# A change to a kernel

A Trainium2 kernel in raw Bass. Each change is traced through the code before it is run; then its result is given, and at the end why.

## The inputs

From the reference program:

~~~python
kernel_name = 'mk_early_fusion_d2_tok_img1024_r4_8a9f63'
~~~

The reference program's inputs, by name, type and shape:

~~~text
x: float32 [32, 3, 96, 96]
txt: float32 [32, 32, 256]
L0_tok_W: float32 [256, 768]
L0_tok_b: float32 [256]
L0_attn_Wq: float32 [256, 256]
L0_attn_bq: float32 [256]
L0_attn_Wk: float32 [256, 256]
L0_attn_bk: float32 [256]
L0_attn_Wv: float32 [256, 256]
L0_attn_bv: float32 [256]
L0_attn_Wo: float32 [256, 256]
L0_attn_bo: float32 [256]
L0_ffn_router_w: float32 [64, 256]
L0_ffn_e_bias: float32 [64]
L0_ffn_Wg: float32 [64, 256, 128]
L0_ffn_Wu: float32 [64, 256, 128]
L0_ffn_Wd: float32 [64, 128, 256]
L0_ffn_SWg: float32 [256, 256]
L0_ffn_SWu: float32 [256, 256]
L0_ffn_SWd: float32 [256, 256]
L1_attn_W_A: float32 [16, 256]
L1_attn_W_V: float32 [256, 256]
L1_attn_W_O: float32 [256, 256]
L1_attn_b_O: float32 [256]
L1_ffn_W1: float32 [8, 256, 1024]
L1_ffn_b1: float32 [8, 1024]
L1_ffn_W2: float32 [8, 1024, 256]
L1_ffn_b2: float32 [8, 256]
L1_ffn_Wr: float32 [256, 8]
L1_ffn_br: float32 [8]
~~~

## The kernel

This version passes the check below. Parts that the changes do not touch are left out, as marked.

~~~python
import concourse.bass as bass
from concourse import mybir
from contextlib import ExitStack
import numpy as np
P = 128
D = 256
DC = D // P
B = 32
NPATCH = 36
NTXT = 32
S = NPATCH + NTXT
T = B * S
NT = T // P
PIN = 768
PC = PIN // P
H = 16
HD = D // H
HC = H // DC
# ... lines 19 to 21 left out
E0, K0, I0 = 64, 8, 128
G0, KG = 8, 4
SCALE0 = 2.5
REPLACED = -3e38
E1, F1 = 8, 1024
# ... lines 27 to 47 left out
NDFT = 2 * S - 1
NF = S
# ... lines 50 to 66 left out
def constants():
    f = np.arange(NF)[None, :]
    j = np.arange(S)[:, None]
    turn = 2 * np.pi * (f * j % NDFT) / NDFT
# ... lines 71 to 107 left out
def early_fusion(nc, a, out, upto=99):
    ctx = ExitStack()
    with ctx:
        k = {}
        def sb(name, shape, dt=fp32, stack=ctx):
            return stack.enter_context(nc.sbuf_tensor(name, shape, dt))
# ... lines 114 to 116 left out
        _, at = constants()
# ... lines 118 to 123 left out
        _, w2, b1, b2 = late_weights
# ... lines 125 to 152 left out
def embed_and_norm(nc, a, k):
# ... lines 154 to 157 left out
    BATCHES = list(zip([0] + ENDS[:-1], ENDS))
    with ExitStack() as st:
# ... lines 160 to 182 left out
        with nc.Block() as block:
# ... lines 184 to 200 left out
            def _(act):
# ... lines 202 to 215 left out
                def root(i):
                    lo, hi = BATCHES[i]
                    act.wait_ge(measured, hi)
                    nc.scalar.activation(std[:, lo:hi], mv[:, lo:hi, 1], ACT.Sqrt, bias=eps[:, 0:1]).then_inc(rooted, 1)
                def move_turned(i):
                    for t in range(*BATCHES[i]):
                        act.wait_ge(turned_back, t + 1)
                        nc.scalar.activation(xT[:, :, t * P:(t + 1) * P],
                                             pn[:, t % 3, 0:D].rearrange("p (c n) -> p c n", c=DC),
                                             ACT.Copy).then_inc(turn_moved, 1)
# ... lines 226 to 240 left out
            def _(pe):
# ... lines 242 to 255 left out
                def turn(i):
                    pe.wait_ge(moved, (i + 1) * DC)
                    for t in range(*BATCHES[i]):
                        if t >= 3:
                            pe.wait_ge(placed, t - 2)
                        for c in range(DC):
                            mm = nc.tensor.transpose(pt[:, t % 3, c * P:(c + 1) * P],
                                                     hflat[:, c, t * P:(t + 1) * P], ident)
                        mm.then_inc(turned, 1)
# ... lines 265 to 283 left out
            def _(dve):
                for i in range(NB):
                    lo, hi = BATCHES[i]
# ... lines 287 to 303 left out
def window_attention(nc, a, k, m, aT, wo):
# ... lines 305 to 308 left out
    TILE = 2 * HD
    BANK = HC // 2 * TILE + HD
    def head_cols(c, m):
        bank = 2 * c + m // (HC // 2)
        first = bank * BANK - bank % 2 * HD + m % (HC // 2) * TILE
        return slice(first, first + TILE)
    with ExitStack() as st:
# ... lines 316 to 328 left out
        outs = sb("outs", [P, 2, S])
# ... lines 330 to 352 left out
        with nc.Block() as block:
# ... lines 354 to 395 left out
            def _(pe):
                def project(w, m, cols):
                    for c in range(DC):
                        mm = nc.tensor.matmul(pjob[:, 0:CB], w[:, c, m * P:(m + 1) * P], cols(c),
                                              start=(c == 0), stop=(c == DC - 1))
                    mm.then_inc(jobs_done, 1)
# ... lines 402 to 419 left out
                def turn(unit, slot4, slot2, first):
                    pe.wait_ge(exped, unit + 1)
                    if not first:
                        pe.wait_ge(turn_moved, unit)
                    for hd in range(HC):
                        mm = nc.tensor.transpose(pturn[0:S, hd // 4, (hd % 4) * S:(hd % 4 + 1) * S],
                                                 probs[:, slot4, hd, :], ident[0:S, 0:S])
                    mm.then_inc(turned, 1)
# ... lines 428 to 474 left out
            def _(dve):
                def add_bias(t):
                    nc.vector.tensor_tensor(h[:, t, :], h[:, t, :], bo[:, :], ALU.add).then_inc(biased, 1)
                def normalise(unit, slot, early=False):
                    dve.wait_ge(weighted, unit + 1)
                    nc.vector.reciprocal(invsum[:, slot, :], pout[:, S:2 * S]).then_inc(inverted, 1)
                    dve.wait_ge(inverted, unit + 1)
                    if not early:
                        dve.wait_ge(placed, unit - 1)
                    nc.vector.tensor_tensor(outs[:, slot, :], pout[:, 0:S], invsum[:, slot, :], ALU.mult)\
                        .then_inc(normalised, 1)
# ... lines 486 to 515 left out
            def _(act):
                scale = float(HD) ** -0.5
# ... lines 518 to 543 left out
                def move_turned(unit, slot):
                    act.wait_ge(turned, unit + 1)
                    nc.scalar.activation(four(probsT[:, slot, :, :]),
                                         pturn[0:S, :, 0:4 * S].rearrange("q g (m n) -> q g m n", n=S),
                                         ACT.Copy).then_inc(turn_moved, 1)
# ... lines 549 to 573 left out
def places(k, st, name, E, K, n_slots):
    sb = lambda n, s, d=fp32: k["sb"](f"{name}_{n}", s, d, st)
    return dict(
# ... lines 577 to 579 left out
        before_b=sb("before_b", [P, P], bf16),
# ... lines 581 to 631 left out
def part_experts_1(nc, k, link, r, counted):
# ... lines 633 to 639 left out
    full, half = r["full_below"][:, :], r["half_below"][:, :]
# ... lines 641 to 646 left out
    for lo, hi in HOT_PARTS:
# ... lines 648 to 654 left out
    for part, (lo, hi) in enumerate(HOT_PARTS):
# ... lines 656 to 660 left out
def count_places(nc, dve, link, r, pcount, ptotal, beyond, ranks_ready, totals_ready):
# ... lines 662 to 680 left out
    for t0, n, ap in banks(pcount, E):
        last = vt(r["rank"][:, t0:t0 + n, :], ap, wide(r["base"], n), ALU.add)
# ... lines 683 to 687 left out
    for t in range(NT):
        last = nc.vector.max(r["slot8"][:, t, :], r["rank"][:, t, :])
# ... lines 690 to 696 left out
def part_experts(nc, k, link, r, counted):
# ... lines 698 to 706 left out
    full, half = r["full_below"][:, :], r["half_below"][:, :]
# ... lines 708 to 722 left out
def attention_and_mixture_0(nc, a, k):
    with ExitStack() as st:
# ... lines 725 to 732 left out
        with ExitStack() as js:
# ... lines 734 to 738 left out
            aT = jb("aT", [P, DC, T])
# ... lines 740 to 746 left out
def join_and_route(nc, k, m, r, aT, wo):
# ... lines 748 to 752 left out
    BATCHES = [(0, 2), (2, 6), (6, 10), (10, 14), (14, NT)]
    batch_of = {t: n for n, (lo, hi) in enumerate(BATCHES) for t in range(lo, hi)}
    with ExitStack() as rs:
# ... lines 756 to 787 left out
        with nc.Block() as block:
# ... lines 789 to 795 left out
            def _(pool):
                nc.gpsimd.memset(eps[:, :], EPS).then_inc(eps_set, 1)
                nc.gpsimd.tensor_copy(r["before_b"][:, :], k["const"]("before")).then_inc(set_up, 1)
# ... lines 799 to 803 left out
                for t in range(SHARED_EARLY):
# ... lines 805 to 807 left out
                    nc.gpsimd.tensor_tensor(hid[:, t % 2, :], gate_act[:, t % 2, :], up_sb[:, t % 2, :],
                                            ALU.mult).then_inc(hid_ready, 1)
# ... lines 810 to 818 left out
                nc.gpsimd.tensor_tensor(coef[:, :, :], score[:, :, :], r["chosen"][:, :, :], ALU.mult).then_inc(weighed, 1)
            @block.scalar
            def _(act):
# ... lines 822 to 826 left out
                for n, (lo, hi) in enumerate(BATCHES):
                    act.wait_ge(measured, hi)
                    nc.scalar.activation(std[:, lo:hi], mv[:, lo:hi, 1], ACT.Sqrt, bias=eps[:, 0:1]).then_inc(rooted, 1)
                    for t in range(lo, hi):
                        act.wait_ge(turned, t + 1)
                        nc.scalar.activation(xT[:, :, t * P:(t + 1) * P],
                                             pturn[:, t % 2, 0:D].rearrange("p (c n) -> p c n", c=DC),
                                             ACT.Copy).then_inc(turn_moved, 1)
                for n in range(3):
                    score_bank(n)
                def move_down(t):
# ... lines 838 to 840 left out
                    nc.scalar.activation(down_sb[:, t % 2, :], pdown[:, t % 2, 0:D], ACT.Copy).then_inc(down_moved, 1)
                for t in range(SHARED_EARLY):
# ... lines 843 to 846 left out
                    nc.scalar.activation(up_sb[:, t % 2, :], pup[:, t % 2, D:2 * D], ACT.Copy).then_inc(up_moved, 1)
# ... lines 848 to 852 left out
            def _(pe):
                def project(t):
                    if t >= 2:
                        pe.wait_ge(added, t - 1)
                    for c in range(DC):
                        mm = nc.tensor.matmul(pproj[:, t % 2, 0:D], aT[:, c, t * P:(t + 1) * P], wo[:, c, :],
                                              start=(c == 0), stop=(c == DC - 1))
                    mm.then_inc(projected, 1)
                def turn(t):
                    pe.wait_ge(normed, t + 1)
                    if t >= 2:
                        pe.wait_ge(turn_moved, t - 1)
                    for c in range(DC):
                        mm = nc.tensor.transpose(pturn[:, t % 2, c * P:(c + 1) * P], xn[:, t, c * P:(c + 1) * P], ident)
                    mm.then_inc(turned, 1)
# ... lines 868 to 889 left out
                        nc.tensor.matmul(pcount[:, t0 // 8, 0:n * E0], r["before_b"][:, :],
                                         chosen_b[:, t0:t0 + n, :].rearrange("p t e -> p (t e)"), start=True, stop=False)
                def counts_of_bank(bank):
                    for u in range(7):
                        t, n = bank * 8 + u, 7 - u
                        last = bank == 0 and u == 6
# ... lines 896 to 913 left out
                pe.wait_ge(added, NT)
# ... lines 915 to 937 left out
            def _(dve):
                def add(t):
                    dve.wait_ge(projected, t + 1)
                    nc.vector.tensor_tensor(h[:, t, :], h[:, t, :], pproj[:, t % 2, 0:D], ALU.add).then_inc(added, 1)
                def state(t):
                    dve.wait_ge(added, t + 1)
                    nc.vector.bn_stats(stats[:, t, :], h[:, t, :]).then_inc(stated, 1)
                def measure(t):
                    dve.wait_ge(stated, t + 1)
                    nc.vector.bn_aggr(mv[:, t, :], stats[:, t, :]).then_inc(measured, 1)
                def normalise(n):
                    lo, hi = BATCHES[n]
                    dve.wait_ge(rooted, n + 1)
                    nc.vector.reciprocal(rstd[:, lo:hi], std[:, lo:hi]).then_inc(inverted, 1)
                    dve.wait_ge(measured, hi)
                    dve.wait_ge(inverted, n + 1)
                    for t in range(lo, hi):
                        nc.vector.tensor_scalar(xn[:, t, :], h[:, t, :], mv[:, t, 0:1], rstd[:, t:t + 1],
                                                ALU.subtract, ALU.mult).then_inc(normed, 1)
# ... lines 957 to 1000 left out
                for t in range(NT):
                    last = nc.vector.max(best8[:, t, :], biased[:, t, :])
                link(last)
                for t in range(NT):
                    last = nc.vector.match_replace(r["rank"][:, t, :], best8[:, t, :], biased[:, t, :], REPLACED)
# ... lines 1006 to 1053 left out
        for kk in range(K0):
# ... lines 1055 to 1057 left out
def expert_tiles_0(nc, a, k, ids, tile_expert_row, x_rows, y_rows, r, coef, wt):
# ... lines 1059 to 1074 left out
    with ExitStack() as es:
# ... lines 1076 to 1088 left out
        (indexed, gathers, turned, turn_moved, up_done, gated, hid_ready, down_done, down_moved, late_in, weighed) = sems(
# ... lines 1090 to 1093 left out
        with nc.Block() as block:
# ... lines 1095 to 1101 left out
            def _(sp):
# ... lines 1103 to 1114 left out
                sp.dma_start(late["b_o"][:, :], a["b_o"].broadcast_to([P, D])).then_inc(late_in, 16)
                sp.dma_start(late["br"][:, :], a["br"].broadcast_to([P, E1])).then_inc(late_in, 16)
# ... lines 1117 to 1145 left out
            def _(pe):
                def turn(n, s, bank):
                    pe.wait_ge(x_in[s], (n + 1) * 16)
                    for c in range(DC):
                        mm = nc.tensor.transpose(pturn[:, bank, c * P:(c + 1) * P], x[:, s, c * P:(c + 1) * P], ident)
                    mm.then_inc(turned, 1)
                def up(j, s, rnd, bank):
# ... lines 1153 to 1157 left out
                    for side, (lane, _) in enumerate(sides):
                        for m in range(2):
                            for c in range(DC):
                                at = c * P + side * wide
                                for rows in range(0, P, wide):
                                    first = (m * DC + c) * I0 + rows
# ... lines 1164 to 1194 left out
            def _(act):
                def move_turned(j, s, bank):
                    act.wait_ge(turned, j + 1)
                    nc.scalar.activation(xt[:, s, :], pturn[:, bank, 0:D], ACT.Copy).then_inc(turn_moved, 1)
# ... lines 1199 to 1221 left out
            def _(dve):
                def multiply(j, s, bank):
                    dve.wait_ge(gated, j + 1)
                    nc.vector.tensor_tensor(hid[:, s, :], gate[:, s, :], pup[:, bank, P:2 * P], ALU.mult)\
                        .then_inc(hid_ready, 1)
# ... lines 1227 to 1231 left out
                def choice_norm(part):
                    if part:
                        dve.wait_ge(weighed, part)
# ... lines 1235 to 1245 left out
                def choice_part(t, part):
                    dve.wait_ge(weighed, 4 + 3 * t + part)
# ... lines 1248 to 1276 left out
                for j in (SLOTS0 - 2, SLOTS0 - 1):
                    multiply(j, j % R, j % 3)
                    move_down(False, j - 2, (j - 2) % R, ROUNDS - 1)
                for j in (SLOTS0 - 2, SLOTS0 - 1):
                    move_down(False, j, j % R, ROUNDS - 1)
def roll_layer(nc, a, k, r, wt, y_rows, shared_up, shared_down):
    h, xn, xT, late, logit1 = k["h"], k["xn"], k["xT"], k["late"], k["logit1"]
    x_rows = k["x_rows_1"]
# ... lines 1285 to 1306 stand in the diff
        for kind, ts in (("in", tiles_in(i - 1)), ("out", tiles_out(i - 3))):
            turns += [(kind, t) for t in ts]
            if ts:
                batches.append((kind, ts[0]))
    turn_at = {key: n for n, key in enumerate(turns)}
    batch_at = {key: n for n, key in enumerate(batches)}
    with ExitStack() as st:
        sb = lambda n, s, d=fp32: k["sb"](f"rl_{n}", s, d, st)
        idx = sb("idx", [P, NT * K0], u32)
        y = sb("y", [P, YR, K0, D])
# ... lines 1317 to 1319 left out
        z = sb("z", [H, GI, S])
        zpeak, zsum = sb("zpeak", [H, GI]), sb("zsum", [H, GI])
        zt = sb("zt", [S, GI, H])
        zf = sb("zf", [NF, 2, 2, GI, H])
        v = sb("v", [S, 2, GI, D])
        term = sb("term", [NF, 2, 4, 2 * D])
        aT = xT
        x4 = sb("x4", [P, 3, D])
        pz = st.enter_context(nc.psum_tensor("rl_pz", [P, 512], fp32))
        po = st.enter_context(nc.psum_tensor("rl_po", [P, 512], fp32))
        pt = st.enter_context(nc.psum_tensor("rl_pt", [P, 512], fp32))
# ... lines 1331 to 1337 stand in the diff
            nc, k, "rl", "indexed set_up added in_measured out_measured logged rooted scaled normed turned turn_moved z_done "
            "z_moved z_shifted exped z_normed z_turned zt_moved zf_done zf_moved v_done v_moved forwarded terms "
            "inverted out_moved projected proj_added logits rows_out chain")
        sh_up, sh_gated, sh_hid, sh_down, sh_added = sems(nc, k, "rl", "sh_up sh_gated sh_hid sh_down sh_added")
        SHARED = list(range(SHARED_EARLY, NT))
        LATE = len(SHARED)
        sh_gate, sh_hidden = x4[:, 0, :], x4[:, 1:3, :]
        sh_pdown = [pr[:, 0, :], pv[:, 0, :]]
        y_in = ring_sems(nc, k, "rl_y_in", YR)
        weights_in, = sems(nc, k, "rl", "weights_in")
        w1, w2, _, _ = k["late_weights"]
        with nc.Block() as block:
# ... lines 1350 to 1356 stand in the diff
                    for t in tiles_out(g):
                        sp.wait_ge(normed, turn_at["out", t] + 1)
                        sp.dma_start(x_rows[t * P:(t + 1) * P, :], xn[:, t, :]).then_inc(rows_out, 16)
                        sp.dma_start(k["h_rows_1"][t * P:(t + 1) * P, 0:D], h[:, t, :]).then_inc(rows_out, 16)
                sp.wait_ge(rows_out, 2 * NT * 16)
                sp.wait_ge(weights_in, 64)
            @block.gpsimd
            def _(pool):
# ... lines 1365 to 1390 stand in the diff
                        paced.append((sh_up, n + 1))
                    if n >= 2:
                        paced.append((sh_down, n - 1))
                for t in range(NT):
                    if t >= YR:
                        pool.wait_ge(added, (t - YR + 1) * K0)
                    for kk in range(K0):
# ... lines 1398 to 1409 stand in the diff
            @block.tensor
            def _(pe):
                def turn(kind, t):
                    n = turn_at[kind, t]
                    pe.wait_ge(normed, n + 1)
                    if n:
                        pe.wait_ge(turn_moved, n)
                    for c in range(DC):
                        mm = nc.tensor.transpose(pt[:, c * P:(c + 1) * P], xn[:, t, c * P:(c + 1) * P], ident)
                    mm.then_inc(turned, 1)
                def mix_logits(g):
                    pe.wait_ge(turn_moved, turn_at["in", tiles_in(g)[-1]] + 1)
                    if g:
                        pe.wait_ge(zf_moved, g)
                    for c in range(DC):
# ... lines 1425 to 1446 stand in the diff
                    for b in range(GI):
                        mm = nc.tensor.transpose(pz[0:S, b * H:(b + 1) * H], z[:, b, :], ident[0:H, 0:H])
                    mm.then_inc(z_turned, 1)
                def forward_mix(g):
                    pe.wait_ge(zt_moved, g + 1)
                    for part in range(2):
# ... lines 1453 to 1498 stand in the diff
                    for c in range(DC):
                        mm = nc.tensor.matmul(plog[:, t * E1:(t + 1) * E1], x4[:, t % 3, c * P:(c + 1) * P],
                                              late["wr"][:, c, :], start=(c == 0), stop=(c == DC - 1))
                    mm.then_inc(logits, 1)
                def shared_first(n):
# ... lines 1504 to 1506 left out
                    for f in range(4):
                        for c in range(DC):
                            mm = nc.tensor.matmul(pf[:, n % 3, f * P:(f + 1) * P], shared_up[:, c, f * P:(f + 1) * P],
# ... lines 1510 to 1519 left out
                for n in range(LATE + 2):
                    if n < LATE:
                        shared_first(n)
# ... lines 1523 to 1590 stand in the diff
                    if g:
# ... lines 1592 to 1602 stand in the diff
                    nc.scalar.activation(std[:, which, a:z], mv[:, which, a:z, 1], ACT.Ln, bias=eps[:, 0:1])\
                        .then_inc(logged, 1)
                    act.wait_ge(logged, batch_at[kind, ts[0]] + 1)
                    nc.scalar.activation(rstd[:, which, a:z], std[:, which, a:z], ACT.Exp, scale=-0.5).then_inc(rooted, 1)
                def normalise(kind, ts):
                    which = int(kind == "out")
                    act.wait_ge(scaled, batch_at[kind, ts[0]] + 1)
                    for t in ts:
                        nc.scalar.activation(xn[:, t, :], h[:, t, :], ACT.Identity, bias=shift[:, which, t:t + 1],
                                             scale=rstd[:, which, t:t + 1]).then_inc(normed, 1)
                def move_turned(kind, t):
                    act.wait_ge(turned, turn_at[kind, t] + 1)
                    if kind == "in":
                        nc.scalar.activation(xT[:, :, t * P:(t + 1) * P], pt[:, 0:D].rearrange("p (c n) -> p c n", c=DC),
                                             ACT.Copy).then_inc(turn_moved, 1)
                    else:
                        if t >= 3:
                            act.wait_ge(logits, t - 2)
                        nc.scalar.activation(x4[:, t % 3, :], pt[:, 0:D], ACT.Copy).then_inc(turn_moved, 1)
# ... lines 1622 to 1624 left out
                def move_mix_turned(g):
                    act.wait_ge(z_turned, g + 1)
                    nc.scalar.activation(zt[:, :, :].rearrange("s b m -> s (b m)"), pz[0:S, 0:GI * H], ACT.Copy)\
                        .then_inc(zt_moved, 1)
# ... lines 1629 to 1635 stand in the diff
                    act.wait_ge(sh_up, n + 1)
                    if n:
                        act.wait_ge(sh_hid, n)
                    nc.scalar.activation(sh_gate, pf[:, n % 3, 0:D], ACT.Silu).then_inc(sh_gated, 1)
                act.wait_ge(set_up, 1)
                tables = mybir.InstLoadActFuncSet(name=nc.get_next_instruction_name(), engine=mybir.EngineType.Activation,
                                                  act_func_set_id=LN_EXP_SET, ins=[], outs=[])
                nc.scalar.add_instruction(tables)
                for i in range(STEPS):
# ... lines 1645 to 1677 stand in the diff
            @block.vector
            def _(dve):
                done = [0]
                def link(ins):
# ... lines 1682 to 1695 stand in the diff
                    nc.vector.bn_aggr(mv[:, which, t, :], stats[:, which, t, :])\
                        .then_inc(out_measured if which else in_measured, 1)
                def scale(kind, ts):
                    which, a, z = int(kind == "out"), ts[0], ts[-1] + 1
                    dve.wait_ge(rooted, batch_at[kind, a] + 1)
                    dve.wait_ge(out_measured if which else in_measured, z)
                    nc.vector.scalar_tensor_tensor(shift[:, which, a:z], mv[:, which, a:z, 0], -1.0, rstd[:, which, a:z],
                                                   ALU.mult, ALU.mult).then_inc(scaled, 1)
                def mix_shift(g):
                    dve.wait_ge(z_moved, g + 1)
                    link(nc.vector.tensor_reduce(zpeak[:, :], z[:, :, :], AX.X, ALU.max))
                    nc.vector.tensor_tensor(z[:, :, :], z[:, :, :], zpeak[:, :].unsqueeze(2).broadcast_to([H, GI, S]),
                                            ALU.subtract).then_inc(z_shifted, 1)
                def mix_norm(g):
                    dve.wait_ge(exped, g + 1)
                    link(nc.vector.tensor_reduce(zsum[:, :], z[:, :, :], AX.X, ALU.add))
# ... lines 1712 to 1735 stand in the diff
                    if n >= 2:
                        dve.wait_ge(sh_down, n - 1)
                    nc.vector.tensor_tensor(sh_hidden[:, n % 2, :], sh_gate, pf[:, n % 3, D:2 * D], ALU.mult).then_inc(sh_hid, 1)
# ... lines 1739 to 1742 left out
                def shared(first, last):
                    for n in range(first, last):
                        if n < LATE:
                            shared_hidden(n)
                        if 0 <= n - 2 < LATE:
                            shared_add(n - 2)
                for i in range(STEPS):
                    g1, g2, g3 = i - 1, i - 2, i - 3
                    has1, has2 = 0 <= g1 < NG, 0 <= g2 < NG
# ... lines 1752 to 1789 stand in the diff
def mixture_1(nc, a, k):
    h = k["h"]
    with ExitStack() as st:
# ... lines 1793 to 1797 left out
        r = dict(E=E1, K=1, n_slots=SLOTS1)
        r["chosen"], r["rank"] = sb("chosen", [P, NT, E1]), sb("rank", [P, NT, E1])
        r["chosen_b"] = sb("chosen_b", [P, NT, E1], bf16)
        r["rank_b"], r["ones_b"] = sb("rank_b", [P, P], bf16), sb("ones_b", [P, P], bf16)
        r["iota_h"], r["token_h"] = sb("iota_h", [P, P], fp16), sb("token_h", [P, NT], fp16)
        r["carry"], r["upto"] = sb("carry", [P, E1 * NT]), sb("upto", [P, E1 * NT])
        r["tiles"], r["tiles_i"] = sb("tiles", [P, E1]), sb("tiles_i", [P, E1], i32)
        r["zeros"], r["ends"], r["base"] = (sb(n, [P, E1]) for n in ("zeros", "ends", "base"))
# ... lines 1806 to 1908 left out
def expert_tiles_1(nc, a, k, r, ids, ids_out, tile_expert_row, x_rows, w1, w2, guessed_in, gate_out):
    ident = k["const"]("ident")
    R = 2
    HB = 4
    PAIRED = LANES1 - 2
    def column(i):
        part = ORDER1[i][0][1]
# ... lines 1916 to 1918 left out
        for lane, part in sides:
# ... lines 1920 to 1922 left out
    with ExitStack() as es:
# ... lines 1924 to 1933 left out
        (turned, turn_moved, up_done, hid_ready, down_done, down_moved, finished) = sems(
# ... lines 1935 to 1940 left out
        with nc.Block() as block:
# ... lines 1942 to 1977 left out
            def _(pool):
                def take_x(j):
                    if j >= R:
                        pool.wait_ge(turned, j - R + 1)
# ... lines 1982 to 2012 left out
            def _(pe):
                def turn(j):
                    s = j % R
                    pe.wait_ge(x_in[s], (j // R + 1) * 16)
                    if j >= R:
                        pe.wait_ge(turn_moved, j - R + 1)
                    for c in range(DC):
                        mm = nc.tensor.transpose(pturn[:, s, c * P:(c + 1) * P], x[:, s, c * P:(c + 1) * P], ident)
                    mm.then_inc(turned, 1)
                def up(j):
# ... lines 2023 to 2027 left out
                    for half in range(FC1 // HB):
                        if j >= R:
                            pe.wait_ge(hid_ready, (j - R) * 2 + half + 1)
                        for f in range(HB):
                            for side, (l, _) in enumerate(sides):
                                for c in range(DC):
                                    for rows in range(0, P, wide):
                                        first, to, at = (half * HB + f) * P + rows, f * P + side * wide, c * P + side * wide
# ... lines 2036 to 2062 left out
            def _(act):
                for j in range(SLOTS1):
                    s, sides = j % R, ORDER1[j]
                    wide = P // len(sides)
                    act.wait_ge(turned, j + 1)
                    if j >= R:
                        act.wait_ge(up_done, (j - R + 1) * 2)
                    nc.scalar.activation(xt[:, s, :], pturn[:, s, 0:D], ACT.Copy).then_inc(turn_moved, 1)
# ... lines 2071 to 2084 left out
            def _(dve):
                for j in range(SLOTS1):
# ... lines 2087 to 2095 left out
                    nc.vector.scalar_tensor_tensor(y[:, s, :], y[:, s, :], hr[:, s, D:D + 1], hr[:, s, 0:D],
                                                   ALU.mult, ALU.add).then_inc(finished, 1)
# ... lines 2098 to 2146 left out
~~~

## The check

Each version is built for the chip and then run in the instruction-level simulator with its race detector on. The run must end, and the outputs must be finite and agree with the reference within bounds. A version can fail by a data race, a semaphore race, a deadlock, NaN or inf, wrong values, a read of memory that it has not written, or a refusal by the build. The simulator fills memory that was never written with NaN and refuses most reads of bytes that still belong to an earlier tile. The race detector takes semaphore waits and drains, with what follows from them, as order. Queue order serves between TensorE's matmuls and transposes, except in the row-tile case below; on another engine it does not order a compute instruction's write after an earlier compute instruction's read, whatever the distance. It also counts as data races, when nothing orders them, two engines on one PSUM bank and 32-partition quadrant, reads included; two matmuls from different row tiles of one tiling mode into one bank and quadrant; and two Pool instructions in which different Q7 cores both read or both write the same 16 partitions, the cores being counted from each operand's start partition. A wait on an engine's compute instruction covers its earlier compute instructions. Most reads of SBUF or PSUM bytes last written under another tensor's name are refused, padding included.

## Change 1, to the kernel above

~~~diff
--- before.py
+++ after.py
@@ -1285,22 +1285,18 @@
     ident = k["const"]("ident")
     fwd = [k["const"]("fwd_re"), k["const"]("fwd_im")]
     inv = [k["const"]("inv_re"), k["const"]("inv_neg"), k["const"]("inv_im"), k["const"]("inv_im")]
-    GI = 4
+    GI = 2
     NG = B // GI
     GC = GI * S
-    CP = 2 * S
     YR = 4
     def tiles_in(g):
         if not 0 <= g < NG:
             return []
-        return list(range(0 if g == 0 else 2 * g + 1, 2 * g + 3))
+        return [0, 1] if g == 0 else [g + 1]
     def tiles_out(g):
         if not 0 <= g < NG:
             return []
-        return list(range(2 * g, NT if g == NG - 1 else 2 * g + 2))
-    def pairs_out(g):
-        ts = tiles_out(g)
-        return [(ts[n] // 2, ts[n:n + 2]) for n in range(0, len(ts), 2)]
+        return [g, g + 1] if g == NG - 1 else [g]
     STEPS = NG + 3
     turns, batches = [], []
     for i in range(STEPS):
@@ -1331,7 +1327,7 @@
         pr = st.enter_context(nc.psum_tensor("rl_pr", [P, 2, D], fp32))
         pv = st.enter_context(nc.psum_tensor("rl_pv", [P, 2, D], fp32))
         pf = st.enter_context(nc.psum_tensor("rl_pf", [P, 3, 512], fp32))
-        plog = po[:, GC:GC + NT * E1]
+        plog = po[:, DC * GC:DC * GC + NT * E1]
         (indexed, set_up, added, in_measured, out_measured, logged, rooted, scaled, normed, turned, turn_moved, z_done, z_moved,
          z_shifted, exped, z_normed, z_turned, zt_moved, zf_done, zf_moved, v_done, v_moved, forwarded, terms,
          inverted, out_moved, projected, proj_added, logits, rows_out, chain) = sems(
@@ -1350,7 +1346,7 @@
             @block.sync
             def _(sp):
                 for g in range(NG):
-                    if g == NG - 4:
+                    if g == NG - 8:
                         for s, e in enumerate(GUESSED[0:2]):
                             sp.dma_start(w1[:, s, :, :], a["w1"][e]).then_inc(weights_in, 16)
                             sp.dma_start(w2[:, s, :, :], a["w2"][e]).then_inc(weights_in, 16)
@@ -1365,26 +1361,6 @@
                 nc.gpsimd.tensor_copy(idx[:, :], r["slot"][:, :, :].rearrange("p t k -> p (t k)")).then_inc(indexed, 1)
                 nc.gpsimd.memset(eps[:, :], EPS).then_inc(set_up, 1)
                 pool.wait_ge(indexed, 1)
-                def first_half(g, kk):
-                    if kk == 1 and g >= 2:
-                        pool.wait_ge(projected, pairs_out(g - 2)[-1][0] + 1)
-                    elif kk == 3:
-                        pool.wait_ge(turned, turn_at["in", tiles_in(g)[-1]] + 1)
-                    elif kk == 4:
-                        pool.wait_ge(z_done, g + 1)
-                    elif kk == 5:
-                        pool.wait_ge(v_done, 2 * g + 1)
-                    elif kk == 7 and g >= 2:
-                        pool.wait_ge(turned, turn_at["out", tiles_out(g - 2)[-1]] + 1)
-                def second_half(g, kk):
-                    if kk == 1:
-                        pool.wait_ge(v_done, 2 * g)
-                    elif kk == 3 and g >= 2:
-                        pool.wait_ge(inverted, 2 * g - 3)
-                    elif kk == 5 and g >= 2:
-                        pool.wait_ge(inverted, 2 * g - 2)
-                    elif kk == 6:
-                        pool.wait_ge(z_turned, g)
                 paced = []
                 for n in range(LATE + 2):
                     if n < LATE:
@@ -1398,12 +1374,6 @@
                         n = t * K0 + kk
                         if 1 <= n <= len(paced):
                             pool.wait_ge(*paced[n - 1])
-                        if t >= YR:
-                            g = max(0, (t - YR - 1) // 2)
-                            if t - YR == tiles_in(g)[-1]:
-                                first_half(g, kk)
-                            elif g:
-                                second_half(g, kk)
                         nc.gpsimd.indirect_dma_start(y[:, t % YR, kk, :], None, y_rows,
                                                      bass.IndirectOffsetOnAxis(ap=idx[:, n:n + 1], axis=0))\
                             .then_inc(y_in[t % YR], 16)
@@ -1425,22 +1395,21 @@
                         mm = nc.tensor.matmul(pz[0:H, 0:GC], late["w_a"][:, c, :], xT[:, c, g * GC:(g + 1) * GC],
                                               start=(c == 0), stop=(c == DC - 1))
                     mm.then_inc(z_done, 1)
-                def values(g, p):
-                    j = g * 2 + p
-                    if j:
-                        pe.wait_ge(v_moved, j)
-                    for b in range(2):
-                        n = j * 2 + b
+                def values(g):
+                    if g:
+                        pe.wait_ge(v_moved, g)
+                    for b in range(GI):
+                        n = g * GI + b
                         for c in range(DC):
                             mm = nc.tensor.matmul(pv[0:S, b, :], xT[:, c, n * S:(n + 1) * S], late["w_v"][:, c, :],
                                                   start=(c == 0), stop=(c == DC - 1))
                     mm.then_inc(v_done, 1)
-                def forward(g, p, part):
-                    n = (g * 2 + p) * 2 + part
-                    pe.wait_ge(v_moved, g * 2 + p + 1)
+                def forward(g, part):
+                    n = g * 2 + part
+                    pe.wait_ge(v_moved, g + 1)
                     if n >= 3:
                         pe.wait_ge(terms, 2 * (n - 2))
-                    nc.tensor.matmul(pf[0:NF, n % 3, :], fwd[part], v[:, g % 2, 2 * p:2 * p + 2, :].rearrange("s b n -> s (b n)"),
+                    nc.tensor.matmul(pf[0:NF, n % 3, :], fwd[part], v[:, g % 2, :, :].rearrange("s b n -> s (b n)"),
                                      start=True, stop=True).then_inc(forwarded, 1)
                 def turn_mix(g):
                     pe.wait_ge(z_normed, g + 1)
@@ -1453,46 +1422,39 @@
                         mm = nc.tensor.matmul(pz[0:NF, (1 + part) * GI * H:(2 + part) * GI * H], fwd[part],
                                               zt[:, :, :].rearrange("s b m -> s (b m)"), start=True, stop=True)
                     mm.then_inc(zf_done, 1)
-                def invert(g, p):
-                    j = g * 2 + p
-                    pe.wait_ge(terms, (j + 1) * 4)
-                    if j:
-                        pe.wait_ge(out_moved, j)
+                def invert(g):
+                    pe.wait_ge(terms, (g + 1) * 4)
+                    if g:
+                        pe.wait_ge(out_moved, g)
                     for c in range(DC):
-                        for b in range(2):
+                        for b in range(GI):
                             for i in range(4):
                                 for half in range(2):
                                     lo = b * D + c * P + half * (P // 2)
                                     mm = nc.tensor.matmul(
-                                        po[half * (P // 2):(half + 1) * (P // 2), (c * 2 + b) * S:(c * 2 + b + 1) * S],
-                                        term[:, j % 2, i, lo:lo + P // 2], inv[i], start=(i == 0), stop=(i == 3))
+                                        po[half * (P // 2):(half + 1) * (P // 2), (c * GI + b) * S:(c * GI + b + 1) * S],
+                                        term[:, g % 2, i, lo:lo + P // 2], inv[i], start=(i == 0), stop=(i == 3))
                     mm.then_inc(inverted, 1)
-                def project(g, m, ts):
-                    pe.wait_ge(out_moved, 2 * (g + 1))
-                    if m:
-                        pe.wait_ge(proj_added, m)
-                    for s, t in enumerate(ts):
+                def project(g):
+                    pe.wait_ge(out_moved, g + 1)
+                    if g:
+                        pe.wait_ge(proj_added, g)
+                    for s, t in enumerate(tiles_out(g)):
                         nc.tensor.matmul(pr[:, s, :], ident, late["b_o"][:, :], start=True, stop=False)
                         for c in range(DC):
                             mm = nc.tensor.matmul(pr[:, s, :], aT[:, c, t * P:(t + 1) * P], late["w_o"][:, c, :],
                                                   start=False, stop=(c == DC - 1))
                     mm.then_inc(projected, 1)
-                def fill(g, n):
-                    if 0 < g <= NG:
+                def fill_logits(g, n):
+                    if g:
                         pe.wait_ge(zf_moved, g)
                     for _ in range(n):
                         nc.tensor.matmul(pz[:, :], r["before_b"][:, :], filler, start=True, stop=True)
                 def fill_values(g, n):
-                    pe.wait_ge(v_moved, g * 2 + 2)
+                    pe.wait_ge(v_moved, g + 1)
                     for _ in range(n):
                         nc.tensor.matmul(pv[:, :, :].rearrange("p b n -> p (b n)"), r["before_b"][:, :], filler,
                                          start=True, stop=True)
-                def fill_mid(g, n):
-                    if not 0 <= g < NG:
-                        return fill(g, n)
-                    pe.wait_ge(z_moved, g + 1)
-                    for _ in range(n):
-                        nc.tensor.matmul(pz[:, :], r["before_b"][:, :], filler, start=True, stop=True)
                 filler = r["chosen_b"][:, :, :].rearrange("p t e -> p (t e)")[:, 0:512]
                 def choose(t):
                     pe.wait_ge(turn_moved, turn_at["out", t] + 1)
@@ -1523,68 +1485,48 @@
                     if n >= 2:
                         shared_second(n - 2)
                 pe.wait_ge(sh_added, LATE)
+                FILLED = (0, 1, NG - 1)
                 for i in range(STEPS):
                     g1, g2, g3 = i - 1, i - 2, i - 3
                     has1, has2 = 0 <= g1 < NG, 0 <= g2 < NG
                     outs = tiles_out(g3)
                     if has2:
-                        forward(g2, 0, 0)
-                        forward(g2, 0, 1)
-                        forward(g2, 1, 0)
+                        forward(g2, 0)
+                        forward(g2, 1)
+                    if g1 in FILLED:
+                        fill_logits(g1, 4)
                     for t in tiles_in(g1):
                         turn("in", t)
-                        fill(g1, 1)
+                    if g1 in FILLED:
+                        fill_logits(g1, 1)
                     if has1:
-                        fill(g1, 1)
                         mix_logits(g1)
-                        values(g1, 0)
-                    if has2:
-                        forward(g2, 1, 1)
-                    if has2 and not has1:
-                        fill(g2 + 1, 8)
-                        invert(g2, 0)
-                        fill(g2 + 1, 4)
-                        invert(g2, 1)
-                        fill(g2 + 1, 2)
-                        for m, ts in pairs_out(g2):
-                            project(g2, m, ts)
-                        for t in outs:
-                            turn("out", t)
-                            fill(g2 + 1, 1)
-                        for t in outs:
-                            choose(t)
-                        fill(g2 + 1, 8)
-                        continue
+                        values(g1)
                     for t in outs:
                         turn("out", t)
-                        fill_mid(g1, 1)
+                    if g1 in FILLED:
+                        fill_values(g1, 4)
+                    if has2 and not has1:
+                        fill_values(g2, 4)
+                    if has2:
+                        invert(g2)
                     if has1:
-                        values(g1, 1)
+                        turn_mix(g1)
+                    if has2:
+                        project(g2)
                     for t in outs:
                         choose(t)
-                    fill_mid(g1, 2)
-                    if has2:
-                        invert(g2, 0)
-                    if has1:
-                        fill_mid(g1, 2)
-                        fill_values(g1, 2)
-                    if has2:
-                        invert(g2, 1)
+                    if g1 in FILLED:
                         fill_values(g1, 2)
                     if has1:
-                        turn_mix(g1)
-                    for m, ts in pairs_out(g2):
-                        project(g2, m, ts)
-                    if has1:
-                        fill_values(g1, 2)
                         forward_mix(g1)
-                        fill_values(g1, 2)
+                    if i == NG + 1:
+                        fill_values(NG - 1, 10)
             @block.scalar
             def _(act):
-                def move_out(g, p):
-                    j = g * 2 + p
-                    act.wait_ge(inverted, j + 1)
-                    nc.scalar.activation(aT[:, :, j * CP:(j + 1) * CP], po[:, 0:DC * CP].rearrange("p (c n) -> p c n", c=DC),
+                def move_out(g):
+                    act.wait_ge(inverted, g + 1)
+                    nc.scalar.activation(aT[:, :, g * GC:(g + 1) * GC], po[:, 0:DC * GC].rearrange("p (c n) -> p c n", c=DC),
                                          ACT.Copy).then_inc(out_moved, 1)
                 def move_mix(g):
                     act.wait_ge(z_done, g + 1)
@@ -1592,11 +1534,11 @@
                         act.wait_ge(z_turned, g)
                     nc.scalar.activation(z[:, :, :].rearrange("m b s -> m (b s)"), pz[0:H, 0:GC], ACT.Copy,
                                          scale=float(HD) ** -0.5).then_inc(z_moved, 1)
-                def move_values(g, p):
+                def move_values(g):
                     if g >= 2:
-                        act.wait_ge(forwarded, (g - 1) * 4)
-                    act.wait_ge(v_done, g * 2 + p + 1)
-                    nc.scalar.activation(v[:, g % 2, 2 * p:2 * p + 2, :], pv[0:S, :, :], ACT.Copy).then_inc(v_moved, 1)
+                        act.wait_ge(forwarded, (g - 1) * 2)
+                    act.wait_ge(v_done, g + 1)
+                    nc.scalar.activation(v[:, g % 2, :, :], pv[0:S, :, :], ACT.Copy).then_inc(v_moved, 1)
                 def root(kind, ts):
                     which, a, z = int(kind == "out"), ts[0], ts[-1] + 1
                     act.wait_ge(out_measured if which else in_measured, z)
@@ -1629,7 +1571,7 @@
                 def move_mix_forwarded(g):
                     act.wait_ge(zf_done, g + 1)
                     if g >= 2:
-                        act.wait_ge(terms, (g - 1) * 8)
+                        act.wait_ge(terms, (g - 1) * 4)
                     nc.scalar.activation(zf[:, g % 2, :, :, :].rearrange("f r b m -> f (r b m)"), pz[0:NF, GI * H:3 * GI * H],
                                          ACT.Copy).then_inc(zf_moved, 1)
                 for n in range(LATE):
@@ -1645,33 +1587,25 @@
                     g1, g2, g3 = i - 1, i - 2, i - 3
                     has1, has2 = 0 <= g1 < NG, 0 <= g2 < NG
                     ins, outs = tiles_in(g1), tiles_out(g3)
-                    if has2 and not has1:
-                        move_out(g2, 0)
-                        move_out(g2, 1)
-                        root("out", outs)
-                        normalise("out", outs)
-                        for t in outs:
-                            move_turned("out", t)
-                        continue
                     if ins:
                         root("in", ins)
                         normalise("in", ins)
                     for t in ins:
                         move_turned("in", t)
+                    if has2 and not has1:
+                        move_out(g2)
                     if outs:
                         root("out", outs)
                         normalise("out", outs)
                     if has1:
                         move_mix(g1)
-                        move_values(g1, 0)
+                        move_values(g1)
                     for t in outs:
                         move_turned("out", t)
                     if has1:
-                        move_values(g1, 1)
                         exp(g1)
-                    if has2:
-                        move_out(g2, 0)
-                        move_out(g2, 1)
+                    if has2 and has1:
+                        move_out(g2)
                     if has1:
                         move_mix_turned(g1)
                         move_mix_forwarded(g1)
@@ -1682,14 +1616,15 @@
                     done[0] += 1
                     ins.then_inc(chain, 1)
                     dve.wait_ge(chain, done[0])
-                def combine(t):
+                def combine(t, first, last):
                     dve.wait_ge(y_in[t % YR], (t // YR + 1) * K0 * 16)
-                    for kk in range(K0):
+                    for kk in range(first, last):
                         if kk:
                             dve.wait_ge(added, t * K0 + kk)
                         nc.vector.scalar_tensor_tensor(h[:, t, :], y[:, t % YR, kk, :], wt[:, t, kk:kk + 1], h[:, t, :],
                                                        ALU.mult, ALU.add).then_inc(added, 1)
-                    dve.wait_ge(added, (t + 1) * K0)
+                    if last == K0:
+                        dve.wait_ge(added, (t + 1) * K0)
                 def measure(kind, t):
                     which = int(kind == "out")
                     link(nc.vector.bn_stats(stats[:, which, t, :], h[:, t, :]))
@@ -1712,24 +1647,24 @@
                     link(nc.vector.reciprocal(zsum[:, :], zsum[:, :]))
                     nc.vector.tensor_tensor(z[:, :, :], z[:, :, :], zsum[:, :].unsqueeze(2).broadcast_to([H, GI, S]),
                                             ALU.mult).then_inc(z_normed, 1)
-                def add_projected(m, ts):
-                    dve.wait_ge(projected, m + 1)
+                def add_projected(g):
+                    ts = tiles_out(g)
+                    dve.wait_ge(projected, g + 1)
                     dve.wait_ge(normed, turn_at["in", ts[-1]] + 1)
                     nc.vector.tensor_tensor(h[:, ts[0]:ts[-1] + 1, :], h[:, ts[0]:ts[-1] + 1, :], pr[:, 0:len(ts), :],
                                             ALU.add).then_inc(proj_added, 1)
-                def multiply(g, p):
-                    j = g * 2 + p
-                    s = j % 2
+                def multiply(g):
+                    s = g % 2
                     dve.wait_ge(zf_moved, g + 1)
-                    if j >= 2:
-                        dve.wait_ge(inverted, j - 1)
+                    if g >= 2:
+                        dve.wait_ge(inverted, g - 1)
                     for i, part, zpart in ((0, 0, 0), (2, 0, 1), (1, 1, 1), (3, 1, 0)):
-                        n = j * 2 + part
+                        n = g * 2 + part
                         dve.wait_ge(forwarded, n + 1)
-                        weights = zf[:, g % 2, zpart, 2 * p:2 * p + 2, :].rearrange("f b m -> f (b m)")
+                        weights = zf[:, s, zpart, :, :].rearrange("f b m -> f (b m)")
                         mm = nc.vector.tensor_tensor(term[:, s, i, :].rearrange("f (m n) -> f m n", n=HD),
                                                      pf[0:NF, n % 3, :].rearrange("f (m n) -> f m n", n=HD),
-                                                     weights.unsqueeze(2).broadcast_to([NF, 2 * H, HD]), ALU.mult)
+                                                     weights.unsqueeze(2).broadcast_to([NF, GI * H, HD]), ALU.mult)
                         mm.then_inc(terms, 1)
                 def shared_hidden(n):
                     dve.wait_ge(sh_gated, n + 1)
@@ -1752,38 +1687,30 @@
                     outs, now = tiles_out(g3), tiles_in(i)
                     if has1:
                         scale("in", tiles_in(g1))
-                    for m, ts in pairs_out(g3):
-                        add_projected(m, ts)
-                    if has2 and not has1:
-                        multiply(g2, 0)
-                        multiply(g2, 1)
-                        for t in outs:
-                            dve.wait_ge(proj_added, t // 2 + 1)
-                            measure("out", t)
-                        scale("out", outs)
-                        continue
+                    if outs:
+                        add_projected(g3)
+                        dve.wait_ge(proj_added, g3 + 1)
                     for t in outs:
-                        dve.wait_ge(proj_added, t // 2 + 1)
                         measure("out", t)
                     if has2:
-                        multiply(g2, 0)
+                        multiply(g2)
                     if outs:
                         scale("out", outs)
                     if i == 0:
-                        shared(0, LATE + 2)
+                        shared(0, 7)
+                        combine(0, 0, K0)
+                        measure("in", 0)
+                        shared(7, LATE + 2)
                         dve.wait_ge(sh_added, LATE)
-                    for t in now[:-1]:
-                        combine(t)
-                        measure("in", t)
                     if has1:
                         mix_shift(g1)
-                    if has2:
-                        multiply(g2, 1)
+                    if now:
+                        combine(now[-1], 0, K0 // 2)
                     if has1:
                         mix_norm(g1)
-                    for t in now[-1:]:
-                        combine(t)
-                        measure("in", t)
+                    if now:
+                        combine(now[-1], K0 // 2, K0)
+                        measure("in", now[-1])
                 dve.wait_ge(logits, NT)
                 link(nc.vector.tensor_tensor(logit1[:, :, :], plog.rearrange("p (t e) -> p t e", e=E1),
                                              late["br"][:, :].unsqueeze(1).broadcast_to([P, NT, E1]), ALU.add))
~~~

### Trace

1. Hunks, in order.
 - Sizes: GI 4→2, so NG=16 and GC=136. `CP` and `pairs_out` go; `tiles_in`, `tiles_out` are redefined; STEPS=19.
 - `plog` starts at `DC * GC` in bank `po`.
 - SP: the weight DMAs start at `g == NG - 8`.
 - Pool: the pacing waits `first_half`/`second_half` go.
 - PE: `values`, `forward`, `invert`, `project` work per group (semaphores v_done, forwarded, inverted, projected; banks pv, pf, po, pr); the fills on pz and pv are rewritten; the step order is rewritten and the tail branch goes.
 - ACT: `move_out`, `move_values`, the zf wait; the step order and the tail branch.
 - DVE: `combine` is split, `add_projected` and `multiply` are per group, `shared` is split around tile 0, and the tail branch goes.

2. Do the tiles cover the groups? Group g reads xT columns 136g to 136g+136, and `[g + 1]` brings columns up to 128(g+2). 136g+136 ≤ 128g+256 holds for g ≤ 15, with equality at 2176 = T. Tile g out ends at 128g+128 ≤ 136(g+1), and the last group gives [15, 16]. `plog` takes 2·136 = 272 to 272+136 = 408 of 512 columns, the same start as before. This closes.

3. Does `aT = xT` overwrite something unread or be overwritten? `move_out(g)` writes columns up to 136(g+1) after `inverted` g+1, which PE issues after `values(g)` and `mix_logits(g)`. At g1=15 tile 16 begins at column 2048, while group 14 ends at 2040. No overlap.

4. Per-group counters, at g=5.
 - `forward`: n=10, 11; `terms` ≥ 2(n−2) = 16, 18. Bank pf[n%3] was last read for n−3, whose two products bring terms to 2(n−2). Right.
 - `multiply` waits `inverted` ≥ 4: term slot 1 was last read by `invert(3)`, count 4. Right.
 - `move_mix_forwarded` waits `terms` ≥ 16, the end of `multiply(3)`, the last reader of zf slot 1. Right.
 - `move_values` waits `forwarded` ≥ 8, the end of `forward(3, 1)`. Right.
 - `proj_added` and `projected` rise once per group, matching `pe.wait_ge(proj_added, g)`.

5. Shapes: v[:, g%2] gives 2·256 = 512 columns for one pf bank. `weights` is [68, 32] broadcast to [68, 32, 16] against 512 products. pz uses 136 columns, then 0:32 and 32:96. All fit.

6. Does PE write bank po while ACT reads it? `choose` writes `plog` in po, which `move_out` reads on all quadrants. In the new order `choose` comes after `project(g2)`, which holds `pe.wait_ge(out_moved, g + 1)`. At i=18 `project(15)` has already waited for 16. Closed. `fill_logits` waits `zf_moved` g, the last ACT read of pz; `fill_values` waits `v_moved` g+1. Closed.

7. Can the split `shared` block the Pool? `combine(0, 0, K0)` needs gathers 0 to 7. Gather 7 waits for paced[6], which is sh_up ≥ 5 when LATE is at least 5 and a later sh_down otherwise. By then `shared(0, 7)` has passed hidden 0 to 6, so PE has reached the needed counts. Pool's remaining `added` wait still protects each y slot. The pacing blocks carried no other ordering: the gathers write only y. Closed.

8. `combine` in halves: the second half starts at kk=4, and `if kk: dve.wait_ge(added, t * K0 + kk)` orders it after kk=3. The final wait runs when `last == K0`, before `measure`. Closed.

9. Middle step, i=7: g1=6, g2=5, g3=4.
 - DVE: scale in, add_projected(4), measure out 4, multiply(5), scale out, mix_shift(6), half of tile 8, mix_norm(6), the other half.
 - ACT: in tile 7 normalised and moved, root and normalise out 4, move_mix, move_values, move_turned out 4, exp, move_out(5), move_mix_turned, move_mix_forwarded.
 - PE: forward(5), turn in 7, mix_logits, values, turn out 4, invert(5), turn_mix(6), project(5), choose(4), forward_mix(6).
 PE's turn out 4 waits on `normed`, which ACT supplies before `move_out`. `invert(5)` then gives `inverted` 6, which `move_out(5)` waits for. No cycle.

10. First steps: at i=1 the two in tiles turn one after the other, each waiting for `turn_moved`, and ACT moves each. `batches` and `turns` list in before out, as ACT and PE do. No cycle.

11. The tail, i=17: g1=16, so has1 is False; g2=15, has2 True; g3=14, outs=[14]. The deleted branch had PE invert and project first, then turn out, matching ACT's `move_out` first. Which orders stand now?
 - PE: `forward(15, 0)`, `forward(15, 1)`, no in tiles, then `for t in outs: turn("out", t)`, then `fill_values(g2, 4)`, then `invert(g2)`.
 - ACT: ins is empty, then `if has2 and not has1: move_out(g2)`, and only after it `root("out", outs)` and `normalise("out", outs)`.
 Is there an increment of `normed` from another place that lets PE pass?

12. Count. `turns` holds 17 in tiles (the last at i=16) and out tiles 0 to 13 before this one, so `turn_at["out", 14]` = 31. PE waits `normed` ≥ 32. Through i=16 ACT has issued 17+14 = 31 increments. The 32nd comes only from `normalise("out", [14])`, which ACT's queue holds behind `move_out(15)`. That first does `act.wait_ge(inverted, 16)`. `inverted` rises once per `invert`; groups 0 to 14 gave 15, and the 16th is `invert(15)`, behind PE's turn. So PE waits for ACT and ACT for PE.

13. Can DVE break it? It runs `add_projected(14)`, measure out 14 and `multiply(15)`, all enabled, then `scale("out", [14])` waits `rooted`, also behind `move_out(15)`. DVE neither increments `normed` nor `inverted`. SP waits for `normed` of tile 14 and stops too. The cycle holds on every schedule, since each engine's waits run in program order in its own stream.

14. i=18 has neither has1 nor has2, so it would have been sound: turns 15 and 16, with `logits` waits 13 and 14 already met. It is not reached.

15. Weighing: the hazards checked on po, pz, pv, pf, term, zf, v and h close on named waits. The one fault is the circular wait at step 17, where ACT's `move_out(15)` precedes out tile 14's normalisation while PE's turn of tile 14 precedes `invert(15)`. It is certain, and it comes before any output is complete. The forecast is a deadlock.

Verdict before the run: it deadlocks (chance of passing: 2 in 100).

### Result

The version deadlocked.

~~~text
DeadlockException: Deadlock detected!
simulate(): machine quiescent with 9 timeline(s) still parked — deadlock:
  Core 0: ACT waits for PE, PE waits for ACT.
  The program has branches, so an instruction said to be still to come may never run.
  Core 0: ACT is stuck at I-13216 (Activation, kernel.py:1529): rl_inverted (Sem124) is 15 and must be >= 16. PE I-12661 (Matmult, kernel.py:1434) would add 1, but comes 39 instructions after I-12620, where PE is stuck.
  Core 0: PE is stuck at I-12620 (EventSemaphore, just before kernel.py:1388): rl_normed (Sem108) is 31 and must be >= 32. ACT I-13222 (Activation, kernel.py:1553) would add 1, but comes 3 instructions after I-13216, where ACT is stuck; 2 more instructions would add to it.
  Core 0: SP is stuck at I-10928 (DMACopy, kernel.py:1355): rl_normed (Sem108) is 31 and must be >= 32. ACT I-13222 (Activation, kernel.py:1553) would add 1, but comes 3 instructions after I-13216, where ACT is stuck; 2 more instructions would add to it.
  Core 0: PL is stuck at I-14187 (EventSemaphore, just before kernel.py:1771): barrier_Pool_Activation_PE_DVE_SP_gather (Sem96) is 0 and must be >= 4. ACT I-14178 (Drain, just before kernel.py:1783) would add 1, but comes 15 instructions after I-13216, where ACT is stuck; 11 more instructions would
~~~

## Trying a fix

Steps 11 to 13 of the trace found this. ACT's `rl_inverted` 15, needing 16, is `move_out(15)`; PE's `rl_normed` 31, needing 32, is its turn of out tile 14. SP needs that same 32; PL's cut line waits at the closing barrier. Moving `move_out(15)` later restores the middle steps' order.

~~~diff
--- before.py
+++ after.py
@@ -1593,6 +1593,4 @@
                     for t in ins:
                         move_turned("in", t)
-                    if has2 and not has1:
-                        move_out(g2)
                     if outs:
                         root("out", outs)
@@ -1605,5 +1603,5 @@
                     if has1:
                         exp(g1)
-                    if has2 and has1:
+                    if has2:
                         move_out(g2)
                     if has1:
~~~

At i=17 ACT now normalises and moves tile 14 before `move_out(15)`. PE can pass its turn, issue `invert(15)` and raise `inverted` to 16; `project(15)` then gets `out_moved` 16 before `choose(14)` writes bank `po`. DVE's `scale` needs only measurements and `rooted`. At i=18 tiles 15 and 16 follow the usual order, with `logits` waits 13 and 14 met. The remaining risk is a fault in that unreached tail or in the values. Chance of passing: 90 in 100.

The patched version passed the check.

The passing run confirms the cycle at `i` = 17 and the reached tail; it was not run on a chip. The patch cures the fault without a new wait. It gives up the early `move_out(15)`: ACT now handles out tile 14 first, so `project(15)` and what follows it wait behind that work. Placing PE's `invert(g2)` and `project(g2)` before the out turns when `has1` is false would be another place.

## Why change 1 failed

The deciding rule is in the code and the message: each engine's waits run in program order, so two engines that each hold the other's missing increment behind their own wait never move.

The passing kernel also put ACT's `move_out` calls first in the tail, but its PE branch `if has2 and not has1:` ran both `invert` calls and `project` before `turn("out", t)`. The change deleted that branch and kept ACT's order.

A chip would hang as well; the Trainium skill's page on debugging hangs lists unsatisfiable semaphore waits as a cause.

The trace in hindsight. The forecast before the run of change 1 was right; steps 11 to 13 decided it.

Step 10 is false where it says of the two first tiles "each waiting for `turn_moved`": for tile 0 `turn_at` is 0 and `if n:` skips the wait, so of these two only the second turn waits. The conclusion stands.

Step 7 says "a later sh_down otherwise": with `LATE` of 3 or less, `paced` has at most 6 entries and gather 7 has no paced wait. `LATE` depends on a constant left out, so that step rests on unprinted lines; its conclusion holds either way.

The pass of the patched version supports the closures in steps 2 to 9, since only the order of ACT at `i` = 17 differs, and step 14's reading of `i` = 18, which the failing version did not reach.

To carry over. When a special tail branch of a software pipeline is folded into the common step, run that tail step on every engine and compare the order of the crossing waits; here ACT kept "move out, then normalise" while PE turned before inverting.
